# A change to a kernel

A Trainium2 kernel in Tile. Each change is traced through the code before it is run; then its result is given, and at the end why.

## The inputs

The reference program's inputs, by name, type and shape:

~~~text
x: float32 [1, 384, 192, 192]
L0_conv_w_qkv: float32 [1152, 384]
L0_conv_b_qkv: float32 [1152]
L0_conv_w_dw: float32 [1152, 1, 3, 3]
L0_conv_b_dw: float32 [1152]
L0_conv_w_proj: float32 [384, 384]
L0_conv_b_proj: float32 [384]
L0_conv_temperature: float32 [8, 1, 1]
L0_conv_a1: float32 [1]
L0_conv_a2: float32 [1]
L0_conv_a3: float32 [1]
L0_conv_a4: float32 [1]
L1_conv_w0: float32 [384, 1, 13, 13]
L1_conv_w1: float32 [384, 1, 5, 5]
L1_conv_w2: float32 [384, 1, 7, 7]
L1_conv_w3: float32 [384, 1, 5, 5]
L1_conv_w4: float32 [384, 1, 3, 3]
L1_conv_w5: float32 [384, 1, 3, 3]
L1_conv_w6: float32 [384, 1, 3, 3]
L1_conv_bn0: float32 [4, 384]
L1_conv_bn1: float32 [4, 384]
L1_conv_bn2: float32 [4, 384]
L1_conv_bn3: float32 [4, 384]
L1_conv_bn4: float32 [4, 384]
L1_conv_bn5: float32 [4, 384]
L1_conv_bn6: float32 [4, 384]
~~~

## The kernel

This version passes the check below. Parts that the changes do not touch are left out, as marked.

~~~python
from contextlib import ExitStack
import concourse.bass as bass
import concourse.tile as tile
from concourse import mybir
from concourse._compat import with_exitstack
F32 = mybir.dt.float32
AF = mybir.ActivationFunctionType
ALU = mybir.AluOpType
AX = mybir.AxisListType
PSUM = bass.MemoryType.PSUM
DRAM = bass.MemoryType.DRAM
P = 128
C = 384
NJ = C // P
H = W = 192
HW = H * W
HS = WS = 96
NG = 32
HEADS = 8
CH = C // HEADS
NPR = HEADS // 2
P2 = 2 * CH
KEEP = (CH // 2, CH * 2 // 3, CH * 3 // 4, CH * 4 // 5)
BRANCHES = ((5, 1), (7, 1), (5, 2), (3, 3), (3, 4), (3, 5))
K0 = 13
PAD = K0 // 2
NS = 112
UQ = 4
MR = H // UQ
BR, BC = 8, 16
NT, NBQ = H // BR, W // BC
NQ = MR + 3
NGR = 5
CC = 8
NE = 4
ME = MR // NE
TE = NT // NE
WP = W + 16
ZS = 24 * BC
NL = P2 // NJ
PLACES = [
# ... lines 42 to 46 left out
def tile_attn_then_large_kernel_conv(ctx: ExitStack, tc: tile.TileContext, a: dict, out: bass.AP):
    nc = tc.nc
    x = a["x"]
    const = ctx.enter_context(tc.tile_pool(name="const", bufs=1))
    dram = ctx.enter_context(tc.tile_pool(name="dram", bufs=1, space=DRAM))
    sums = dram.tile([C, HS * WS], F32, name="sums")
    pds = [dram.tile([2, P, HS // 2 * WS], F32, name=f"pd{j}") for j in range(NJ)]
    zds = [dram.tile([P, UQ * 32, ZS], F32, name=f"zd{j}") for j in range(NJ)]
    KX = BC - 1 + K0 + 32 - K0
    wfd = dram.tile([C, KX * K0], F32, name="wfd")
    ident = const.tile([P, P], F32, name="ident")
    CG = C // NG
    MORE = [-P * (j + 1) % CG for j in range(2)]
    gm = const.tile([P, NJ, NG], F32, name="gm")
    gmt = const.tile([NG, C + 2 * P], F32, name="gmt")
    shift = const.tile([P, NJ], F32, name="shift")
    def rsqrt(pool, v, eps, name):
        shape = list(v.shape)
        ve = pool.tile(shape, F32, name=f"{name}_ve")
        nc.vector.tensor_scalar(ve, v, eps, None, ALU.add)
        r = pool.tile(shape, F32, name=f"{name}_r")
# ... lines 68 to 70 left out
        t = pool.tile(shape, F32, name=f"{name}_t")
# ... lines 72 to 76 left out
    def group_stats(pool, psum, mv, name, gw, terms, outs, apart=False):
        ks = [k for k, _ in terms]
        own = slice(ks[0], ks[-1] + 1)
        nk = mv.shape[1]
        def mean_of(r):
            ps = psum.tile([NG, 1], F32, tag="gs", name=f"{name}_ps")
            for k in ks:
                nc.tensor.matmul(ps, lhsT=gw[k], rhs=r[:, k, 0:1], start=(k == ks[0]), stop=(k == ks[-1]))
            return ps
        ps = mean_of(mv)
        mean = pool.tile([NG, 1], F32, name=f"{name}_mean")
        yield
        nc.vector.tensor_copy(mean, ps)
        yield
        pb = psum.tile([P, nk, 1], F32, tag="gs", name=f"{name}_pb")
        for k, j in terms:
            nc.tensor.matmul(pb[:, k], lhsT=gmt[:, j * P : (j + 1) * P], rhs=mean, start=True, stop=True)
        s = pool.tile([P, nk, 1], F32, name=f"{name}_s")
        if apart:
            yield
        nc.vector.tensor_sub(s[:, own], mv[:, own, 0:1], pb[:, own])
        nc.vector.tensor_mul(s[:, own], s[:, own], s[:, own])
        nc.vector.tensor_add(s[:, own], s[:, own], mv[:, own, 1:2])
        yield
        if not apart:
            yield
        pv = mean_of(s)
        var = pool.tile([NG, 1], F32, name=f"{name}_var")
        if apart:
            yield
        nc.vector.tensor_copy(var, pv)
        r = yield from rsqrt(pool, var, 1e-5, name)
        sb = pool.tile([NG, 2], F32, name=f"{name}_sb")
        nc.vector.tensor_copy(sb[:, 0:1], r)
        nc.vector.scalar_tensor_tensor(sb[:, 1:2], mean, -1.0, r, ALU.mult, ALU.mult)
        yield
        if not apart:
            yield
        pc = psum.tile([P, NJ, 2], F32, tag="gs", name=f"{name}_pc")
        for j in outs:
            nc.tensor.matmul(pc[:, j], lhsT=gmt[:, j * P : (j + 1) * P], rhs=sb, start=True, stop=True)
        return pc
    def in_one(gen):
        while True:
            try:
                next(gen)
            except StopIteration as e:
                return e.value
    R = 4
    NB = HS // R
    SR = 2
    ctx_x = ExitStack()
    ax = ctx_x.enter_context(tc.tile_pool(name="ax", bufs=4, side="right"))
    xts = {}
    def load(B, sb):
        row0 = (B % NB * R + sb * SR) * 2
        xt = ax.tile([P, NJ, 2 * SR * W], F32, tag="xt", name=f"xt_{B}_{sb}")
        nc.sync.dma_start(
            out=xt,
            in_=x[:, row0 * W : (row0 + 2 * SR) * W].rearrange("(j p) n -> p j n", p=P),
        )
        xts[B, sb] = xt
    gn0 = const.tile([P, NJ, 2], F32, name="gn0")
    mv0 = const.tile([P, NJ, 2], F32, name="mv0")
    mvx = const.tile([P, 7, 2], F32, name="mvx")
    BY_ACT = (4, 7, 10, 13, 16, 19)
    PART = len(BY_ACT) * R / HS
    PARTS = (1 - PART, PART)
    terms = [(0, NJ), (1, 0), (2, 0), (3, NJ + 1), (4, 1), (5, 1), (6, 2)]
    ctx_v, ctx_a, ctx_qk = ExitStack(), ExitStack(), ExitStack()
    vpool = ctx_v.enter_context(tc.tile_pool(name="vpool", bufs=1))
    v = vpool.tile([P, NJ, HS, WS], F32, name="v")
    ssq = vpool.tile([P, 2 * NJ, NB], F32, name="ssq")
    bd = vpool.tile([P, NPR, P], F32, name="bd")
    aq = ctx_a.enter_context(tc.tile_pool(name="aq", bufs=1))
    NM = 3 * NJ
    nqk = 2 * NJ
    bq = aq.tile([P, NM], F32, name="bq")
    wd = aq.tile([P, NM, 9], F32, name="wd")
    bdw = aq.tile([P, NM], F32, name="bdw")
    wqk = aq.tile([P, NJ, 2 * C], F32, name="wqk")
    wqkv = a["wqkvT"].rearrange("(j p) o -> p j o", p=P)
    gps = ctx_a.enter_context(tc.tile_pool(name="gram", bufs=1, space=PSUM))
    gram = gps.tile([2 * CH, NPR, 2 * CH], F32, name="gram")
    qkvps = ctx_a.enter_context(tc.tile_pool(name="qkvps", bufs=2, space=PSUM))
    free = v.rearrange("p j h w -> p (j h w)")
    ZQ = 32 * NJ // NB
    FB = R * 2 * W
    HB = FB // 2
    NKEEP = 2
    EARLY = [(B, m) for B in range(6) for m in range(NJ)]
    LATE = 2
    o = 3 * ZQ * K0 * BC + 7 * BC
    kept = {}
    for j in range(2):
        for b in range(EARLY[-1][0] + 1 - NKEEP):
            kept[j, b] = free[:, o : o + FB]
            o += FB
    halves = [t[:, HB:] for t in kept.values()]
    begun = {}
    o_spare = o
    for key in EARLY:
        if halves and key[0] >= NKEEP:
            begun[key] = halves.pop(0)
        else:
            begun[key] = free[:, o : o + HB]
            o += HB
    spares = []
# ... lines 185 to 190 left out
    def halved(t):
        return t.rearrange("p (r w) -> p r w", r=SR)
    filled = []
    def fill(B, m, sb):
        if sb == 0 and (B, m) in begun:
            ps = qkvps.tile([P, SR, 512], F32, tag="qkv", name="qkv")
            nc.scalar.copy(ps[:, :, : 2 * W], halved(begun[B, m]))
            filled.append(ps)
    summed = set()
    def in_first(B, sb, j):
        return j < 2 if B < NKEEP else sb * NJ + j < 4
    def sum_up(t, xs, B, sb, j):
        xv = xs.rearrange("p (r y w x) -> p r y w x", r=SR, y=2, x=2)
        nc.gpsimd.tensor_add(t, xv[:, :, 0, :, 0], xv[:, :, 0, :, 1])
        nc.gpsimd.tensor_add(t, t, xv[:, :, 1, :, 0])
        nc.gpsimd.tensor_add(t, t, xv[:, :, 1, :, 1])
        o = (B % NB * R + sb * SR) * WS
        nc.gpsimd.dma_start(
            out=sums[j * P : (j + 1) * P, o : o + SR * WS], in_=t.rearrange("p r w -> p (r w)")
        )
        summed.add((B, sb, j))
    ctx_m = ExitStack()
    ctx_m.enter_context(tc.manual_schedule())
    with (
        tc.tile_pool(name="s1", bufs=1) as s1,
        tc.tile_pool(name="sx", bufs=1) as sx,
        tc.tile_pool(name="s_ps", bufs=2, space=PSUM) as s_ps,
    ):
        bn = s1.tile([P, NJ, 4, 7], F32, name="bn")
# ... lines 220 to 225 left out
        FX = NKEEP * FB
        NX = (HW - FX) // FB
        NS0 = 2 * 2 * 2
        ring += [sx.tile([P, FB], F32, name=f"xs{n}") for n in range(5)]
        stats = s1.tile([P, NJ, NS0 + NX * (FB // 512), 6], F32, name="stats")
        wf = s1.tile([P, NJ, KX, K0], F32, name="wf")
        nc.gpsimd.memset(wf, 0.0)
        wbs = []
        for i, (k, _) in enumerate(((K0, 1),) + BRANCHES):
            wb = s1.tile([P, NJ, k, k], F32, name=f"wb{i}")
            nc.gpsimd.dma_start(
                out=wb.rearrange("p j a b -> p j (a b)"), in_=a[f"w{i}"].rearrange("(j p) s -> p j s", p=P)
            )
            wbs.append(wb)
        xss, waiting = {}, list(range(NJ * NX))
        def load_blocks():
            while waiting:
                n = waiting[0]
                j, b = divmod(n, NX)
                if (j, b) in kept:
                    xs = kept[j, b]
                elif ring:
                    xs = ring.pop(0)
                else:
                    return
                eng = nc.scalar if n < 8 else nc.gpsimd if n % 2 == 1 else nc.sync
                eng.dma_start(out=xs, in_=x[j * P : (j + 1) * P, FX + b * FB : FX + (b + 1) * FB])
                xss[waiting.pop(0)] = xs
                if len(xss) == 2:
                    yield
        loading = load_blocks()
        next(loading)
        scale = in_one(rsqrt(s1, bn[:, :, 3, :], 1e-5, "bn"))
        nc.vector.tensor_mul(scale, scale, bn[:, :, 0, :])
        sh = s1.tile([P, NJ, 7], F32, name="sh")
        nc.vector.tensor_mul(sh, bn[:, :, 2, :], scale)
        nc.vector.tensor_sub(sh, bn[:, :, 1, :], sh)
        nc.vector.tensor_reduce(shift, sh, AX.X, ALU.add)
        assert next(loading, loading) is loading
        nc.gpsimd.dma_start(out=gm, in_=a["gm"].rearrange("(j p) g -> p j g", p=P))
        nc.gpsimd.dma_start(out=gmt[:, :C], in_=a["gmt"])
        nc.gpsimd.dma_start(out=ident, in_=a["ident"])
        nc.gpsimd.dma_start(out=bq[:, :nqk], in_=a["b_qkv"][:, :nqk])
        nc.gpsimd.dma_start(
            out=wd[:, :nqk], in_=a["w_dw"][: nqk * P].rearrange("(m p) t -> p m t", p=P)
        )
        nc.gpsimd.dma_start(out=bdw[:, :nqk], in_=a["b_dw"][:, :nqk])
        gwt = s1.tile([P, 2 * NJ - 2, NG], F32, name="gw")
        gw = []
        for j in range(2):
            e = stats[:, j].rearrange("p n s -> p (n s)")
            gw += [e[:, -3 * NG : -2 * NG], gwt[:, 2 * j], gwt[:, 2 * j + 1]]
        gw.append(gm[:, 2])
        def merge():
            c0 = BC - 1
            for j in range(NJ):
                nc.gpsimd.tensor_scalar(wf[:, j, c0 : c0 + K0, :], wbs[0][:, j], scale[:, j, 0:1], None, ALU.mult)
                yield
                for i, (k, r) in enumerate(BRANCHES):
                    o = PAD - r * (k - 1) // 2
                    n = r * (k - 1) + 1
                    zv = wf[:, j, c0 + o : c0 + o + n : r, o : o + n : r]
                    wb = wbs[i + 1][:, j]
                    nc.gpsimd.tensor_scalar(wb, wb, scale[:, j, i + 1 : i + 2], None, ALU.mult)
                    nc.gpsimd.tensor_add(zv, zv, wb)
                    yield
                if j > 0:
                    continue
                for jj in range(2):
                    g = P * (jj + 1) // CG
                    nc.gpsimd.memset(gw[3 * jj], 0.0)
                    nc.gpsimd.memset(gw[3 * jj][:, g : g + 1], MORE[jj] / P / CG)
                    for q, part in enumerate(PARTS):
                        nc.gpsimd.tensor_scalar(gw[3 * jj + 1 + q], gm[:, jj], part, None, ALU.mult)
                    yield
                    k = P * (jj + 1) - 1
                    nc.gpsimd.tensor_copy(
                        gmt[:, C + jj * P : C + (jj + 1) * P], gmt[:, k : k + 1].to_broadcast([NG, P])
                    )
                    yield
        merging = merge()
        def sum_one():
            if early_sums:
                t, B, sb, j = early_sums.pop(0)
                o = NJ * HS * WS - (len(early_sums) % 2 + 1) * SR * WS
                sum_up(free[:, o : o + SR * WS].rearrange("p (r w) -> p r w", r=SR), t, B, sb, j)
        def rows_stats(n):
            xt = xts[n // 2, n % 2]
            for j in range(NJ):
                nc.vector.bn_stats(stats[:, j, 2 * n, :], xt[:, j, :512])
                nc.vector.bn_stats(stats[:, j, 2 * n + 1, :], xt[:, j, 512:])
        def ready(B, sb, j):
            t = xts[B, sb][:, j] if B < NKEEP else kept[j, B - NKEEP][:, :HB]
            nc.scalar.activation(t, t, AF.Identity, bias=gn0[:, j, 1:2], scale=gn0[:, j, 0:1])
            early_sums.append((t, B, sb, j))
            pieces[B, sb, j] = t
        def multiply(B, m, js, ps=None):
            start = ps is None
            if start:
                ps = qkvps.tile([P, SR, 512], F32, tag="qkv", name="qkv")
            for r in range(SR):
                for j in js:
                    nc.tensor.matmul(
                        ps[:, r, : 2 * W],
                        lhsT=wqk[:, j, m * P : (m + 1) * P],
                        rhs=pieces[B, 0, j][:, r * 2 * W : (r + 1) * 2 * W],
                        start=(start and j == js[0]),
                        stop=(j == js[-1]),
                        skip_group_check=not start,
                    )
            return ps
        def put_by(B, m, ps):
            nc.scalar.copy(halved(begun[B, m]), ps[:, :, : 2 * W])
        def first_chunk():
            pc = yield from group_stats(s1, s_ps, mvx, "ga", gw, terms[:3], (0,), True)
            yield
            nc.vector.tensor_copy(gn0[:, 0], pc[:, 0])
            yield
            blocks = sorted({B for B, _ in EARLY if B >= NKEEP})
            ready(blocks[0], 0, 0)
            for B, m in EARLY:
                if B < NKEEP:
                    continue
                ps = multiply(B, m, (0,))
                if m == 0 and B + 1 in blocks:
                    ready(B + 1, 0, 0)
                if m > 0 and B - NKEEP < 2 * NKEEP // (NJ - 1) and m < NJ:
                    n = (B - NKEEP) * (NJ - 1) + m - 1
                    ready(n // 2, n % 2, 0)
                put_by(B, m, ps)
                yield
                yield
        def early():
            pc = yield from group_stats(s1, s_ps, mvx, "ge", gw, terms[1:6], (1,), True)
            yield
            nc.vector.tensor_copy(gn0[:, 1], pc[:, 1])
            ready(0, 0, 1)
            for n, (B, m) in enumerate(EARLY):
                if m == 0 and B < EARLY[-1][0]:
                    ready(B + 1, 0, 1)
                ps = multiply(B, m, (0, 1)) if B < NKEEP else multiply(B, m, (1,), filled.pop(0))
                if n + 1 == NKEEP * NJ:
                    fill(*EARLY[n + 1], 0)
                if n == len(EARLY) - 1:
                    yield True
                put_by(B, m, ps)
                if NKEEP * NJ - 1 <= n < len(EARLY) - 2:
                    fill(*EARLY[n + 2], 0)
                if n < NKEEP:
                    ready(n, 1, 1)
                if n >= len(EARLY) - LATE - 1:
                    yield True
        def normalize(B, sb, j):
            xt = xts[B, sb]
            nc.scalar.activation(xt[:, j], xt[:, j], AF.Identity, bias=gn0[:, j, 1:2], scale=gn0[:, j, 0:1])
        early_sums, pieces = [], {}
        begin, first = first_chunk(), early()
        going = False
        pivot = s1.tile([P, 2, 2], F32, name="pivot")
        acc = s1.tile([P, 2, len(BY_ACT), 2], F32, name="acc")
        done = [NS0] * NJ
        for n in range(NJ * NX):
            if n in (1, 3, 5, 7):
                rows_stats(n // 2)
            j, b = divmod(n, NX)
            xt = xss.pop(n)
            if j < 2 and b in BY_ACT:
                sums2 = acc[:, j, BY_ACT.index(b)]
                nc.scalar.activation(xt, xt, AF.Identity, bias=pivot[:, j, 0:1], accum_out=sums2[:, 0:1])
                nc.scalar.activation(xt, xt, AF.Square, accum_out=sums2[:, 1:2])
            else:
                for q in range(FB // 512):
                    nc.vector.bn_stats(stats[:, j, done[j], :], xt[:, q * 512 : (q + 1) * 512])
                    done[j] += 1
                    if j == 1:
                        next(begin, None)
                    if j == 2 and not going:
                        going = next(first)
                if j < 2 and b == 0:
                    nc.vector.bn_aggr(pivot[:, j], stats[:, j, NS0 : done[j]].rearrange("p n s -> p (n s)"))
                    nc.vector.tensor_scalar(pivot[:, j, 0:1], pivot[:, j, 0:1], -1.0, None, ALU.mult)
            if (j, b) not in kept:
                ring.append(xt)
            for _ in load_blocks():
                pass
            next(merging, None)
            if going and n % 2 == 1:
                sum_one()
            if j < 2 and b == NX - 16:
                w = P * (j + 1)
                nc.scalar.dma_start(
                    out=spares[j], in_=x[w : w + MORE[j], :].rearrange("c (k n) -> (c k) n", k=P // MORE[j])
                )
                nc.scalar.dma_start(out=wqk[:, j, :C], in_=wqkv[:, j, :C])
            if j < 2 and b == NX - 6:
                k = HW * MORE[j] // P // 384
                sy = stats[:, j, -k:]
                for q in range(k):
                    nc.vector.bn_stats(sy[:, q, :], spares[j][:, q * 384 : (q + 1) * 384])
                nc.vector.bn_aggr(mvx[:, 3 * j, :], sy.rearrange("p n s -> p (n s)"))
            if b == NX - 1:
                nc.vector.bn_aggr(
                    mvx[:, (1, 4, 6)[j], :], stats[:, j, : done[j]].rearrange("p n s -> p (n s)")
                )
                if j < 2:
                    m = mvx[:, 3 * j + 2, :]
                    nc.vector.tensor_reduce(m, acc[:, j].rearrange("p n s -> p s n"), AX.X, ALU.add)
                    nc.vector.tensor_scalar(m, m, 1.0 / len(BY_ACT) / FB, None, ALU.mult)
                    t = s1.tile([P, 1], F32, name=f"sq{j}")
                    nc.vector.tensor_mul(t, m[:, 0:1], m[:, 0:1])
                    nc.vector.tensor_sub(m[:, 1:2], m[:, 1:2], t)
                    nc.vector.tensor_sub(m[:, 0:1], m[:, 0:1], pivot[:, j, 0:1])
        nc.sync.dma_start(out=wqk[:, 2, :C], in_=wqkv[:, 2, :C])
        nc.sync.dma_start(out=wqk[:, :, C:], in_=wqkv[:, :, C : 2 * C])
        nc.sync.dma_start(
            out=wfd.rearrange("(j p) s -> p j s", p=P), in_=wf.rearrange("p j x y -> p j (x y)")
        )
        last = group_stats(s1, s_ps, mvx, "g0", gw, terms[4:], (2,))
        for _ in range(5):
            next(last)
        next(first)
        pc = in_one(last)
        nc.vector.tensor_copy(gn0[:, 2:], pc[:, 2:])
        normalize(0, 0, 2)
        next(first)
        fill(0, 0, 0)
        normalize(0, 1, 2)
        next(first)
        assert next(first, first) is first
    mv1 = const.tile([P, NJ, 2], F32, name="mv1")
    pre = const.tile([P, NJ, 2], F32, name="pre")
    bpj = const.tile([P, NJ], F32, name="bpj")
    quarter = const.tile([P, NJ], F32, name="quarter")
    ctx_l1 = ExitStack()
    with ctx_v:
        NEG = -(2.0**127)
        a2 = ctx_a.enter_context(tc.tile_pool(name="a2", bufs=1))
        aw = ctx_a.enter_context(tc.tile_pool(name="aw", bufs=1))
        a1 = ctx_qk.enter_context(tc.tile_pool(name="a1", bufs=1))
        trps = ctx_qk.enter_context(tc.tile_pool(name="trps", bufs=2, space=PSUM))
        jps = ctx_qk.enter_context(tc.tile_pool(name="jps", bufs=1, space=PSUM))
        wv = a2.tile([P, NJ, C], F32, name="wv")
        def load_v(c):
            m = nqk + c
            for q, n, ch in PLACES[c]:
                nc.sync.dma_start(out=wv[:, :, c * P + q : c * P + q + n], in_=wqkv[:, :, 2 * C + ch : 2 * C + ch + n])
                mm, p = divmod(2 * C + ch, P)
                nc.sync.dma_start(out=bq[q : q + n, m : m + 1], in_=a["b_qkv"][p : p + n, mm : mm + 1])
                nc.sync.dma_start(out=bdw[q : q + n, m : m + 1], in_=a["b_dw"][p : p + n, mm : mm + 1])
                nc.sync.dma_start(out=wd[q : q + n, m, :], in_=a["w_dw"][2 * C + ch : 2 * C + ch + n, :])
        gap = free[:, 3 * ZQ * K0 * BC : 3 * ZQ * K0 * BC + 7 * BC]
        nc.gpsimd.memset(gap, 0.0)
        def clear(n):
            j, n = divmod(n, 2 * UQ)
            u, below = divmod(n, 2)
            o, k = ((4 + u + K0) * BC, 7 - u) if below else (0, 4 + u)
            zd = zds[j]
            nc.gpsimd.dma_start(
                out=bass.AP(
                    zd.tensor, zd.offset + u * 32 * ZS + o, [[UQ * 32 * ZS, P], [ZS, 32], [1, k * BC]]
                ),
                in_=gap[:, : k * BC].unsqueeze(1).to_broadcast([P, 32, k * BC]),
            )
        pool_t = []
        for m in range(NM):
            pt = (a1 if m < 2 * NJ else a2).tile([P, R + 2, WS + 2], F32, name=f"pooled{m}")
# ... lines 492 to 495 left out
        def rows(b):
            k0 = 1 if b == 0 else 0
            return k0, R - k0, R - k0 + (1 if b == NB - 1 else 0)
        accs = {}
        def normalize(B, sb, j):
            if B < NKEEP and j < 2 or B == 0:
                return
            xt = xts[B, sb]
            nc.scalar.activation(xt[:, j], xt[:, j], AF.Identity, bias=gn0[:, j, 1:2], scale=gn0[:, j, 0:1])
        def add_up(B, sb, j):
            if in_first(B % NB, sb, j) == (B < NB) and (B, sb, j) not in summed:
                t = aw.tile([P, SR, WS], F32, tag="sum", name="sum", bufs=2)
                sum_up(t, xts[B, sb][:, j], B, sb, j)
        def project(B, m, sb):
# ... lines 510 to 512 left out
            else:
                ps = qkvps.tile([P, SR, 512], F32, tag="qkv", name="qkv")
# ... lines 515 to 527 left out
        def pool(m, sb, ps):
            mx = aw.tile([P, SR, WS], F32, tag="mx", name="mx", bufs=2)
            nc.vector.tensor_reduce(
                mx,
                ps[:, :, : 2 * W].rearrange("p r (y w x) -> p r w y x", y=2, x=2),
                AX.XY,
                ALU.max,
            )
            k = 2 + sb * SR
            nc.scalar.activation(
                pool_t[m][:, k : k + SR, 1 : 1 + WS], mx, AF.Identity, bias=bq[:, m : m + 1]
            )
        def begin(b, m):
# ... lines 541 to 544 left out
            else:
                acc = a1.tile([P, R + 1, WS], F32, name=f"acc_{b}_{m}", tag="acc", bufs=8)
# ... lines 547 to 568 left out
        def end(b, m):
            if m < 2 * NJ:
                na = rows(b)[2]
                junk = jps.tile([P, R + 1, WS], F32, name=f"junk_{b}_{m}", tag="junk")
                nc.scalar.activation(
                    junk[:, :na], accs[b, m][:, :na], AF.Square, accum_out=ssq[:, m, b : b + 1]
                )
            if b < NB - 1:
                pt = pool_t[m]
                nc.scalar.copy(pt[:, 0:2, 1 : 1 + WS], pt[:, R : R + 2, 1 : 1 + WS])
        def turn(b, i):
            n = min(P, rows(b)[2] * WS - i * P)
            qk = []
            for s in range(2):
                ps = trps.tile([P, C], F32, tag="tr", name="tr")
                for j in range(NJ):
                    acc = accs[b, s * NJ + j].rearrange("p r w -> p (r w)")
                    nc.tensor.transpose(ps[:n, j * P : (j + 1) * P], acc[:, i * P : i * P + n], ident)
                t = a1.tile([P, C], F32, tag=f"qk{s}", name=f"qk{s}")
                nc.scalar.copy(t[:n], ps[:n])
                qk.append(t)
            return qk, n, (b, i) == (0, 0), (b, i) == (NB - 1, chunks(NB - 1) - 1)
        def chunks(b):
            return -(-rows(b)[2] * WS // P)
        def add_gram(qk, n, first, last):
            for pr in range(NPR):
                cols = slice(pr * 2 * CH, (pr + 1) * 2 * CH)
                nc.tensor.matmul(
                    gram[:, pr, :],
                    lhsT=qk[0][:n, cols],
                    rhs=qk[1][:n, cols],
                    start=(first and pr == 0),
                    stop=(last and pr == NPR - 1),
                    skip_group_check=True,
                )
# ... lines 604 to 629 left out
        def attend(c1, c_ps):
            half = c1.tile([P2, 2], F32, name="half")
            nc.sync.dma_start(out=half, in_=a["half"])
            shid = c1.tile([P, 3 * P], F32, name="shid")
            nc.sync.dma_start(out=shid, in_=a["shid"])
            temp = c1.tile([P2, NPR], F32, name="temp")
# ... lines 636 to 641 left out
            gain = c1.tile([P2, len(KEEP)], F32, name="gain")
# ... lines 643 to 645 left out
            wide = c1.tile([P2, NPR, P], F32, name="wide")
            nc.gpsimd.memset(wide, 0.0)
            nc.gpsimd.memset(bd, 0.0)
            some = [c1.tile([P2, NPR, 8], F32, name=f"some{n}") for n in range(2)]
# ... lines 650 to 652 left out
            ss = c1.tile([P, 2 * NJ], F32, name="ss")
# ... lines 654 to 656 left out
            rn = c1.tile([P, 2 * NJ], F32, name="rn")
# ... lines 658 to 660 left out
            t = c1.tile([P, 2 * NJ], F32, name="rnt")
# ... lines 662 to 667 left out
            rb = c1.tile([P, NJ, P2], F32, name="rb")
# ... lines 669 to 671 left out
            rkp = c_ps.tile([P2, C], F32, name="rkp", tag="att")
            for j in range(NJ):
                nc.tensor.matmul(rkp[:, j * P : (j + 1) * P], lhsT=rb[:, j], rhs=ident, start=True, stop=True)
            rqp = c_ps.tile([P2, NPR], F32, name="rqp", tag="att")
# ... lines 676 to 686 left out
            rk = c1.tile([P2, NPR, P2], F32, name="rk")
            nc.scalar.copy(rk.rearrange("p a b -> p (a b)"), rkp)
            yield
            rqt = c1.tile([P2, NPR], F32, name="rqt")
            nc.vector.tensor_copy(rqt, rqp)
            gs = c1.tile([P2, NPR, P2], F32, name="gs")
            nc.vector.tensor_mul(gs, gram, rk)
            yield
            s = c1.tile([P2, NPR, CH], F32, name="s")
# ... lines 696 to 702 left out
            mx = c1.tile([P2, NPR], F32, name="mxs")
            nc.vector.tensor_reduce(mx, s, AX.X, ALU.max)
            e = c1.tile([P2, NPR, CH], F32, name="e")
# ... lines 706 to 708 left out
            at = c1.tile([P2, NPR, CH], F32, name="at")
            def soft(i, left):
                me = c1.tile([P2, NPR, CH], F32, name=f"me{i}")
                nc.vector.scalar_tensor_tensor(me, left, NEG, e, ALU.is_equal, ALU.mult)
                zs = c1.tile([P2, NPR], F32, name=f"zs{i}")
# ... lines 714 to 725 left out
            top = c1.tile([P2, NPR, 8], F32, name="top")
            for i, kk in enumerate(KEEP):
                while taken < kk:
                    n = min(8, kk - taken)
                    rest = c1.tile([P2, NPR, CH], F32, name=f"left{i}_{taken}")
# ... lines 731 to 738 left out
                    left, taken = rest, taken + n
                yield from soft(i, left)
            def places(pr):
                if pr == NJ:
                    return [(0, P2, 0)]
                return [(q, n, ch - pr * P2) for q, n, ch in PLACES[pr][:-1]]
            for pr in range(NPR):
                for q, n, o in places(pr):
                    for h in range(2):
                        lo, hi = max(o, h * CH), min(o + n, (h + 1) * CH)
                        if lo < hi:
                            nc.vector.tensor_scalar(
                                wide[:, pr, q + lo - o : q + hi - o],
                                at[:, pr, lo - h * CH : hi - h * CH],
                                half[:, h : h + 1],
                                None,
                                ALU.mult,
                            )
                yield
            yield
            for pr in range(NPR):
                bp = c_ps.tile([P, P2], F32, name=f"bdp{pr}", tag="att")
                k = P if pr < NJ else P2
                nc.tensor.matmul(bp[:k], lhsT=wide[:, pr, :k], rhs=ident[:P2, :P2], start=True, stop=True)
                yield
                for q, n, o in places(pr):
                    nc.scalar.copy(bd[:k, pr, q : q + n], bp[:k, o : o + n])
                yield
        late = {}
        def at(step, f, *args):
            late.setdefault(step, []).append((f, args))
        turned = []
        def turn_next(b, i):
            turned.append(turn(b, i))
        def gram_next():
            add_gram(*turned.pop(0))
        attention = []
        def begin_attention():
            ctx_qk.close()
            c1 = ctx_qk.enter_context(tc.tile_pool(name="c1", bufs=1))
            c_ps = ctx_qk.enter_context(tc.tile_pool(name="c_ps", bufs=2, space=PSUM))
            attention.append(attend(c1, c_ps))
        turns = [m + s * NJ for m in range(NJ) for s in range(2)] + [2 * NJ + m for m in range(NJ)]
        steps = [
            (B, u, turns[(2 * NJ if B >= NB else 0) + u // 2], u % 2)
            for B in range(2 * NB)
            for u in range(2 * NJ if B >= NB else 4 * NJ)
        ]
        with ctx_m:
            for sb in range(2):
                for j in range(NJ):
                    normalize(0, sb, j)
                    add_up(0, sb, j)
            for s, (B, u, m, sb) in enumerate(steps):
                b = B % NB
                if u == 0 and 1 <= B < 2 * NB - 1:
                    for i in range(2):
                        load(B + 1, i)
                for f, args in late.pop(s, ()):
                    f(*args)
                if attention:
                    next(attention[0], None)
                ps = project(B, m, sb)
                if s + 1 < len(steps):
                    n = steps[s + 1]
                    fill(n[0], n[2], n[3])
                pool(m, sb, ps)
                if B < NB and u == 4:
                    clear(b)
                if B < NB and u == 8:
                    strip(b)
                if 8 <= s < 8 + NJ:
                    load_v(s - 8)
                if B + 1 < 2 * NB:
                    ahead = (u - 6,) if B < NB else (2 * u - 6, 2 * u - 5)
                    for n in ahead:
                        if 0 <= n < 2 * NJ:
                            normalize(B + 1, *divmod(n, NJ))
                            at(s + 1, add_up, B + 1, *divmod(n, NJ))
                if sb == 1:
                    at(s + 1, begin, b, m)
                    for h in range(2):
                        at(s + 2 + h, taps, b, m, h)
                    at(s + 4, end, b, m)
                    if m == 2 * NJ - 1:
                        for i in range(chunks(b)):
                            at(s + 4 + i, turn_next, b, i)
                            at(s + 5 + i, gram_next)
                        if b == NB - 1:
# ... lines 828 to 835 left out
        RB = 4
        NBK = RB * WS
        NBB = HS // RB
        b2 = ctx_v.enter_context(tc.tile_pool(name="b2", bufs=1))
        wp = b2.tile([P, NJ, C], F32, name="wp")
        stats_s = b2.tile([P, NJ, NBB, 6], F32, name="stats_s")
        smj = {}
        def load_sum(n):
            i, b = divmod(n, NBB)
            smj[n] = b2.tile([P, NBK], F32, tag="smj", name=f"smj_{n}", bufs=5)
            nc.sync.dma_start(out=smj[n], in_=sums[i * P : (i + 1) * P, b * NBK : (b + 1) * NBK])
        with (
            tc.tile_pool(name="bx", bufs=3) as bx,
            tc.tile_pool(name="bg", bufs=3) as bg,
            tc.tile_pool(name="b1", bufs=1) as b1,
            tc.tile_pool(name="b1_ps", bufs=2, space=PSUM) as b1_ps,
        ):
            nc.sync.dma_start(out=bpj, in_=a["b_proj"])
            def load_sums(b):
                sm = bx.tile([P, NJ - 1, NBK], F32, tag="sm", name=f"sm_{b}")
                nc.sync.dma_start(
                    out=sm, in_=sums[P:, b * NBK : (b + 1) * NBK].rearrange("(j p) n -> p j n", p=P)
                )
                return sm
            def sum_stats(b):
                sm = sms.pop(0)
                for j in range(1, NJ):
                    nc.vector.bn_stats(stats_s[:, j, b, :], sm[:, j - 1])
            heads = [slice(NL * c, NL * c + NL) for c in range(NJ)]
            def of_block(c, b):
                return v[:, c, b * RB : (b + 1) * RB, :].rearrange("p r w -> p (r w)")
            def gather(b):
                hx = b1.tile([P2, NBK], F32, tag="hx", name=f"hx_{b}", bufs=3)
                for c, p in enumerate(heads):
                    nc.gpsimd.tensor_copy(hx[p], of_block(c, b)[p])
                return hx
            with tc.manual_schedule():
                t = b1.tile([P, NJ], F32, name="t")
                nc.vector.reciprocal(t, gn0[:, :, 0])
                nc.vector.tensor_scalar(quarter, t, 0.25, None, ALU.mult)
                nc.vector.tensor_mul(t, t, gn0[:, :, 1])
                nc.vector.tensor_sub(pre[:, :, 0], bpj, t)
                nc.vector.memset(mv1, 1.0)
                d = b1.tile([P, 2, 1], F32, name="d")
                nc.vector.tensor_sub(d, mvx[:, 1:5:3, 0:1], mvx[:, 2:6:3, 0:1])
                nc.vector.tensor_mul(d, d, d)
                nc.vector.tensor_scalar(d, d, PART * (1 - PART), None, ALU.mult)
                for q, part in enumerate(PARTS):
                    nc.vector.scalar_tensor_tensor(d, mvx[:, q + 1 : q + 5 : 3, 1:2], part, d, ALU.mult, ALU.add)
                nc.vector.tensor_copy(mv0[:, :2, 1:2], d)
                nc.vector.tensor_copy(mv0[:, 2, 1:2], mvx[:, 6, 1:2])
                hxs = [gather(b) for b in range(2)]
                sms = [load_sums(b) for b in range(2)]
                for c in range(NJ):
                    for q, n, ch in PLACES[c]:
                        nc.sync.dma_start(out=wp[q : q + n, c, :], in_=a["wprojT"][ch : ch + n, :])
                for b in range(NBB):
                    if b + 2 < NBB:
                        hxs.append(gather(b + 2))
                    if b >= 2:
                        sum_stats(b - 2)
                        sms.append(load_sums(b))
                    pss = []
                    for c in range(NPR):
                        k = P if c < NJ else P2
                        ps = b1_ps.tile([P, NBK], F32, tag=f"av{c}", name="av")
                        nc.tensor.matmul(
                            ps[:k],
                            lhsT=bd[:k, c, :k],
                            rhs=of_block(c, b) if c < NJ else hxs.pop(0),
                            start=True,
                            stop=True,
                        )
                        pss.append(ps)
                    for c in range(NJ):
                        nc.scalar.activation(of_block(c, b), pss[c], AF.Gelu)
                    g = bg.tile([P2, NBK], F32, tag="gx", name=f"gx_{b}")
                    nc.scalar.activation(g, pss[NJ][:P2], AF.Gelu)
                    for c, p in enumerate(heads):
                        if c == 0:
                            nc.scalar.copy(of_block(c, b)[p], g[p])
                        else:
                            nc.vector.tensor_copy(of_block(c, b)[p], g[p])
                for b in range(NBB - 2, NBB):
# ... lines 920 to 922 left out
        NK = C // CC
        KK = P // CC
        l1 = ctx_l1.enter_context(tc.tile_pool(name="l1", bufs=1, side="right"))
        l1a = ctx_l1.enter_context(tc.tile_pool(name="l1a", bufs=1, side="right"))
        d1 = ctx_l1.enter_context(tc.tile_pool(name="d1", bufs=1, side="right"))
        d_ps = ctx_l1.enter_context(tc.tile_pool(name="d_ps", bufs=1, space=PSUM))
        l_ps = ctx_l1.enter_context(tc.tile_pool(name="l_ps", bufs=4, space=PSUM))
        par = l1.tile([P, KK, NJ, 2], F32, name="par")
        edge = l1.tile([P, 2, KK, NJ, 2], F32, name="edge")
        cb = l1.tile([P, C], F32, name="cb")
        xn, xp = [], []
        def patches(pool, i):
            t = pool.tile([P, ME + 1, WP], F32, name=f"xn{i}")
            nc.gpsimd.memset(t[:, :, :PAD], 0.0)
            nc.gpsimd.memset(t[:, :, PAD + W :], 0.0)
            xn.append(t)
            t = pool.tile([P, CC, NQ, NBQ], F32, name=f"xp{i}")
            xp.append(t)
        def xn_of(k):
            return xn[max(0, k - 1) % 2]
        patches(l1, 0)
        mask = l1.tile([P, UQ, BC], F32, name="mask")
        nc.vector.tensor_copy(mask, ident.rearrange("p (u c) -> p u c", u=UQ)[:, :, PAD : PAD + BC])
        sdb = l1.tile([P, C], F32, name="sdb")
        inside = d1.tile([P, 2], F32, name="inside")
# ... lines 948 to 952 left out
        of = d1.tile([P, KK], F32, name="of")
        nc.vector.tensor_reduce(of, idv, AX.X, ALU.add)
        nth = d1.tile([P, CC], F32, name="nth")
        nc.vector.tensor_reduce(nth, ident.rearrange("p (k c) -> p c k", c=CC), AX.X, ALU.add)
        spread = d1.tile([P, UQ, CC, NE], F32, name="spread")
# ... lines 958 to 960 left out
        def derive(i, stats):
            mvs = d1.tile([P, 2], F32, name="mvs", tag="mvs")
            nc.vector.bn_aggr(mvs, stats_s[:, i].rearrange("p n s -> p (n s)"))
            t = d1.tile([P, 1], F32, name="t", tag="t")
# ... lines 965 to 967 left out
            mvt = d1.tile([P, 2], F32, name="mvt", tag="mvt")
# ... lines 969 to 979 left out
            chp = d1.tile([P, nj, 2], F32, name="chp", tag="chp")
            nc.vector.tensor_copy(chp, pc[:, own])
            sd = d1.tile([P, nj], F32, name="sd", tag="sd")
            nc.vector.reciprocal(sd, chp[:, :, 0])
            mean = d1.tile([P, nj], F32, name="mean", tag="mean")
# ... lines 985 to 987 left out
            dd = d1.tile([P, KK, nj * 2], F32, name="dd", tag="dd")
# ... lines 989 to 993 left out
            sv = d1.tile([P, 2, nj, P], F32, name="sv", tag="sv")
# ... lines 995 to 998 left out
            pp = d_ps.tile([P, KK, nj * 2], F32, tag="gs", name=f"pp{i}")
# ... lines 1000 to 1007 left out
            ps = d_ps.tile([P, 2, nj, P], F32, tag="gs", name=f"shp{i}")
# ... lines 1009 to 1023 left out
        def rotate(kind, k, turn, shape, n):
            pool, bufs = (l1a, 1) if turn % n == 0 else (pools["more"], n - 1)
            return pool.tile(shape, F32, tag=kind, name=f"{kind}_{k}", bufs=bufs)
# ... lines 1027 to 1061 left out
        def load_taps(k, eng=nc.sync, n=CC):
            wt = taps[k] = rotate("wt", k, k, [P, CC, ZS], 3)
            j, kk = divmod(k, KK)
            for c in range(0, CC, n):
                c0 = kk * CC + c
                eng.dma_start(out=wt[:, c : c + n], in_=zds[j][c0 : c0 + n].rearrange("c p z -> p c z"))
                yield
        def patch(k, lo=0, hi=CC):
            for c in range(lo, hi):
                cc = k * CC + c
                w = taps[k][:, c, 10 * BC : 14 * BC]
                nc.vector.scalar_tensor_tensor(
                    w, mask.rearrange("p u x -> p (u x)"), sdb[:, cc : cc + 1], w, ALU.mult, ALU.add
                )
        def residual(k, eng=nc.gpsimd, n=ME + 1):
            for m0 in range(0, ME + 1, n):
                m1 = min(m0 + n, ME + 1)
                rv = raws[k][:, m0:m1].rearrange("p m (w x) -> p (m w) x", x=2)
                uv = ups[k][:, m0:m1].rearrange("p m w -> p (m w)")
                eng.tensor_add(rv, rv, uv.unsqueeze(2).to_broadcast([P, (m1 - m0) * WS, 2]))
                yield
        def normalize1(k, i):
            j, kk = divmod(k, KK)
            raw, t = raws[k], xn_of(k)
            m0, m1, pr = ((1, ME, par), (0, 1, edge[:, 0]), (ME, ME + 1, edge[:, 1]))[i]
            nc.scalar.activation(
                t[:, m0:m1, PAD : PAD + W],
                raw[:, m0:m1],
                AF.Identity,
                bias=pr[:, kk, j, 1:2],
                scale=pr[:, kk, j, 0:1],
            )
# ... lines 1094 to 1107 left out
        def convolve(k, c, co):
            wt, d = taps[k], xp[k % 2]
            ps = l_ps.tile([P, NT, NBQ], F32, tag="conv", name="conv")
# ... lines 1111 to 1122 left out
        def finish(k, co, lo, n=TE, engines=(nc.gpsimd,)):
            o = lo.tile([P, TE, 2, W], F32, tag="o", name=f"o_{k}")
# ... lines 1125 to 1143 left out
        def all_of(gen):
            for _ in gen:
                pass
        running = []
        def advance():
            for g in list(running):
                if next(g, running) is running:
                    running.remove(g)
        with (
            tc.tile_pool(name="by", bufs=3) as by,
            tc.tile_pool(name="b2_ps", bufs=3, space=PSUM) as b2_ps,
        ):
            stats1 = l1.tile([P, NJ, NBB, 6], F32, name="stats_t")
            with tc.manual_schedule():
                for n in range(NJ * NBB):
# ... lines 1159 to 1164 left out
                    ps = b2_ps.tile([P, NBK], F32, tag="pj", name="pj")
# ... lines 1166 to 1173 left out
                    pj = by.tile([P, 2, RB // 2, WS], F32, tag="pjs", name="pjs", bufs=6)
# ... lines 1175 to 1180 left out
                    t = by.tile([P, NBK], F32, tag="cell", name="cell", bufs=1)
# ... lines 1182 to 1223 left out
    with (
        tc.tile_pool(name="l2", bufs=1) as l2,
        tc.tile_pool(name="more", bufs=1) as more,
        tc.tile_pool(name="lo", bufs=2) as lo,
    ):
        pools["more"] = more
        with tc.manual_schedule():
# ... lines 1231 to 1234 left out
            for k in range(NK):
# ... lines 1236 to 1240 left out
                co = lo.tile([P, CC, NT, NBQ], F32, tag="co", name=f"co_{k}")
# ... lines 1242 to 1260 left out
def kernel(**inputs):
# ... lines 1262 to 1264 left out
    def get(name):
        return np.asarray(inputs[name])
# ... lines 1267 to 1294 left out
    for name, v in arrays.items():
        aps[name] = nc.dram_tensor(f"in_{name}", v.shape, mybir.dt.from_np(v.dtype), kind="ExternalInput").ap()
    out = nc.dram_tensor("out_0", (C, H, W), F32, kind="ExternalOutput").ap()
# ... lines 1298 to 1302 left out
~~~

## The check

Each version is built for the chip and then run in the instruction-level simulator with its race detector on. The run must end, and the outputs must be finite and agree with the reference within bounds. A version can fail by a data race, a semaphore race, a deadlock, NaN or inf, wrong values, a read of memory that it has not written, or a refusal by the build. The simulator fills memory that was never written with NaN and refuses most reads of bytes that still belong to an earlier tile. Tile gives a tile its slot at its first write; tiles of one tag take their slots in the order in which the code first writes them, while other ready work may be reordered; a deadlock over slots is found when the kernel is built. The race detector takes semaphore waits and drains, with what follows from them, as order. Queue order serves between TensorE's matmuls and transposes, except in the row-tile case below; on another engine it does not order a compute instruction's write after an earlier compute instruction's read, whatever the distance. It also counts as data races, when nothing orders them, two engines on one PSUM bank and 32-partition quadrant, reads included; two matmuls from different row tiles of one tiling mode into one bank and quadrant; and two Pool instructions in which different Q7 cores both read or both write the same 16 partitions, the cores being counted from each operand's start partition. A wait on an engine's compute instruction covers its earlier compute instructions. Most reads of SBUF or PSUM bytes last written under another tensor's name are refused, padding included.

## Change 1, to the kernel above

~~~diff
--- before.py
+++ after.py
@@ -138,11 +138,10 @@
         xts[B, sb] = xt
     gn0 = const.tile([P, NJ, 2], F32, name="gn0")
     mv0 = const.tile([P, NJ, 2], F32, name="mv0")
-    mvx = const.tile([P, 7, 2], F32, name="mvx")
-    BY_ACT = (4, 7, 10, 13, 16, 19)
-    PART = len(BY_ACT) * R / HS
-    PARTS = (1 - PART, PART)
-    terms = [(0, NJ), (1, 0), (2, 0), (3, NJ + 1), (4, 1), (5, 1), (6, 2)]
+    mvx = const.tile([P, 4 * NJ, 2], F32, name="mvx")
+    BY_ACT = ((4, 7, 10, 13, 16, 19),) * 2 + ((1, 7),)
+    PARTS = [(1 - (len(bs) + 1) * R / HS, R / HS, len(bs) * R / HS) for bs in BY_ACT]
+    terms = [(4 * j + q, j if q else NJ + j) for j in range(NJ) for q in range(j // 2, 4)]
     ctx_v, ctx_a, ctx_qk = ExitStack(), ExitStack(), ExitStack()
     vpool = ctx_v.enter_context(tc.tile_pool(name="vpool", bufs=1))
     v = vpool.tile([P, NJ, HS, WS], F32, name="v")
@@ -270,12 +269,15 @@
             out=wd[:, :nqk], in_=a["w_dw"][: nqk * P].rearrange("(m p) t -> p m t", p=P)
         )
         nc.gpsimd.dma_start(out=bdw[:, :nqk], in_=a["b_dw"][:, :nqk])
-        gwt = s1.tile([P, 2 * NJ - 2, NG], F32, name="gw")
-        gw = []
-        for j in range(2):
+        gwt = s1.tile([P, 2, NG], F32, name="gw")
+        e = bn.rearrange("p j q i -> p (j q i)")
+        gw = [gwt[:, 0], gwt[:, 1], e[:, :NG], e[:, NG : 2 * NG]]
+        for j in range(NJ):
             e = stats[:, j].rearrange("p n s -> p (n s)")
-            gw += [e[:, -3 * NG : -2 * NG], gwt[:, 2 * j], gwt[:, 2 * j + 1]]
-        gw.append(gm[:, 2])
+            gw += [e[:, -36 - n * NG : -36 - (n - 1) * NG] for n in (1, 2)] if j < 2 else [e[:, -NG:]]
+        o = NJ * HS * WS - 2 * SR * WS
+        gw += [free[:, o - n * NG : o - (n - 1) * NG] for n in (1, 2)]
+        gw = dict(zip((k for k, _ in terms), gw))
         def merge():
             c0 = BC - 1
             for j in range(NJ):
@@ -291,13 +293,13 @@
                     yield
                 if j > 0:
                     continue
+                for k, jj in terms:
+                    if jj < NJ:
+                        nc.gpsimd.tensor_scalar(gw[k], gm[:, jj], PARTS[jj][k % 4 - 1], None, ALU.mult)
                 for jj in range(2):
                     g = P * (jj + 1) // CG
-                    nc.gpsimd.memset(gw[3 * jj], 0.0)
-                    nc.gpsimd.memset(gw[3 * jj][:, g : g + 1], MORE[jj] / P / CG)
-                    for q, part in enumerate(PARTS):
-                        nc.gpsimd.tensor_scalar(gw[3 * jj + 1 + q], gm[:, jj], part, None, ALU.mult)
-                    yield
+                    nc.gpsimd.memset(gw[4 * jj], 0.0)
+                    nc.gpsimd.memset(gw[4 * jj][:, g : g + 1], MORE[jj] / P / CG)
                     k = P * (jj + 1) - 1
                     nc.gpsimd.tensor_copy(
                         gmt[:, C + jj * P : C + (jj + 1) * P], gmt[:, k : k + 1].to_broadcast([NG, P])
@@ -337,7 +339,7 @@
         def put_by(B, m, ps):
             nc.scalar.copy(halved(begun[B, m]), ps[:, :, : 2 * W])
         def first_chunk():
-            pc = yield from group_stats(s1, s_ps, mvx, "ga", gw, terms[:3], (0,), True)
+            pc = yield from group_stats(s1, s_ps, mvx, "ga", gw, terms[:4], (0,), True)
             yield
             nc.vector.tensor_copy(gn0[:, 0], pc[:, 0])
             yield
@@ -356,7 +358,7 @@
                 yield
                 yield
         def early():
-            pc = yield from group_stats(s1, s_ps, mvx, "ge", gw, terms[1:6], (1,), True)
+            pc = yield from group_stats(s1, s_ps, mvx, "ge", gw, terms[1:8], (1,), True)
             yield
             nc.vector.tensor_copy(gn0[:, 1], pc[:, 1])
             ready(0, 0, 1)
@@ -381,16 +383,29 @@
         early_sums, pieces = [], {}
         begin, first = first_chunk(), early()
         going = False
-        pivot = s1.tile([P, 2, 2], F32, name="pivot")
-        acc = s1.tile([P, 2, len(BY_ACT), 2], F32, name="acc")
+        pivot = s1.tile([P, NJ, 2], F32, name="pivot")
+        acc = s1.tile([P, NJ, len(BY_ACT[0]), 2], F32, name="acc")
+        def aggregate(j, q, n0, n1):
+            nc.vector.bn_aggr(mvx[:, 4 * j + q], stats[:, j, n0:n1].rearrange("p n s -> p (n s)"))
         done = [NS0] * NJ
         for n in range(NJ * NX):
             if n in (1, 3, 5, 7):
                 rows_stats(n // 2)
             j, b = divmod(n, NX)
             xt = xss.pop(n)
-            if j < 2 and b in BY_ACT:
-                sums2 = acc[:, j, BY_ACT.index(b)]
+            if b == NX - 1:
+                n0 = done[j]
+                aggregate(j, 1, 0, n0)
+                na = len(BY_ACT[j])
+                m = mvx[:, 4 * j + 3, :]
+                nc.vector.tensor_reduce(m, acc[:, j, :na].rearrange("p n s -> p s n"), AX.X, ALU.add)
+                nc.vector.tensor_scalar(m, m, 1.0 / na / FB, None, ALU.mult)
+                t = s1.tile([P, 1], F32, name="sq")
+                nc.vector.tensor_mul(t, m[:, 0:1], m[:, 0:1])
+                nc.vector.tensor_sub(m[:, 1:2], m[:, 1:2], t)
+                nc.vector.tensor_sub(m[:, 0:1], m[:, 0:1], pivot[:, j, 0:1])
+            if b in BY_ACT[j]:
+                sums2 = acc[:, j, BY_ACT[j].index(b)]
                 nc.scalar.activation(xt, xt, AF.Identity, bias=pivot[:, j, 0:1], accum_out=sums2[:, 0:1])
                 nc.scalar.activation(xt, xt, AF.Square, accum_out=sums2[:, 1:2])
             else:
@@ -401,7 +416,7 @@
                         next(begin, None)
                     if j == 2 and not going:
                         going = next(first)
-                if j < 2 and b == 0:
+                if b == 0:
                     nc.vector.bn_aggr(pivot[:, j], stats[:, j, NS0 : done[j]].rearrange("p n s -> p (n s)"))
                     nc.vector.tensor_scalar(pivot[:, j, 0:1], pivot[:, j, 0:1], -1.0, None, ALU.mult)
             if (j, b) not in kept:
@@ -422,25 +437,15 @@
                 sy = stats[:, j, -k:]
                 for q in range(k):
                     nc.vector.bn_stats(sy[:, q, :], spares[j][:, q * 384 : (q + 1) * 384])
-                nc.vector.bn_aggr(mvx[:, 3 * j, :], sy.rearrange("p n s -> p (n s)"))
+                nc.vector.bn_aggr(mvx[:, 4 * j, :], sy.rearrange("p n s -> p (n s)"))
             if b == NX - 1:
-                nc.vector.bn_aggr(
-                    mvx[:, (1, 4, 6)[j], :], stats[:, j, : done[j]].rearrange("p n s -> p (n s)")
-                )
-                if j < 2:
-                    m = mvx[:, 3 * j + 2, :]
-                    nc.vector.tensor_reduce(m, acc[:, j].rearrange("p n s -> p s n"), AX.X, ALU.add)
-                    nc.vector.tensor_scalar(m, m, 1.0 / len(BY_ACT) / FB, None, ALU.mult)
-                    t = s1.tile([P, 1], F32, name=f"sq{j}")
-                    nc.vector.tensor_mul(t, m[:, 0:1], m[:, 0:1])
-                    nc.vector.tensor_sub(m[:, 1:2], m[:, 1:2], t)
-                    nc.vector.tensor_sub(m[:, 0:1], m[:, 0:1], pivot[:, j, 0:1])
+                aggregate(j, 2, n0, done[j])
         nc.sync.dma_start(out=wqk[:, 2, :C], in_=wqkv[:, 2, :C])
         nc.sync.dma_start(out=wqk[:, :, C:], in_=wqkv[:, :, C : 2 * C])
         nc.sync.dma_start(
             out=wfd.rearrange("(j p) s -> p j s", p=P), in_=wf.rearrange("p j x y -> p j (x y)")
         )
-        last = group_stats(s1, s_ps, mvx, "g0", gw, terms[4:], (2,))
+        last = group_stats(s1, s_ps, mvx, "g0", gw, terms[5:], (2,))
         for _ in range(5):
             next(last)
         next(first)
@@ -452,6 +457,7 @@
         normalize(0, 1, 2)
         next(first)
         assert next(first, first) is first
+        assert next(begin, begin) is begin
     mv1 = const.tile([P, NJ, 2], F32, name="mv1")
     pre = const.tile([P, NJ, 2], F32, name="pre")
     bpj = const.tile([P, NJ], F32, name="bpj")
@@ -772,6 +778,28 @@
             turned.append(turn(b, i))
         def gram_next():
             add_gram(*turned.pop(0))
+        def input_variance():
+            mv = mvx.rearrange("p (j q) s -> p j q s", q=4)
+            d = aw.tile([P, NJ, 2], F32, name="d")
+            d2 = aw.tile([P, NJ, 2], F32, name="d2")
+            e = aw.tile([P, NJ, 1], F32, name="e")
+            mean1 = mv[:, :, 1:2, 0]
+            yield nc.vector.tensor_sub(d, mv[:, :, 2:4, 0], mean1.to_broadcast([P, NJ, 2]))
+            yield nc.vector.tensor_mul(d2, d, d)
+            for js in (slice(0, 2), slice(2, NJ)):
+                p = PARTS[js.start]
+                var = mv0[:, js, 1:2]
+                yield nc.vector.tensor_scalar(e[:, js], d[:, js, 0:1], p[1], None, ALU.mult)
+                yield nc.vector.scalar_tensor_tensor(
+                    e[:, js], d[:, js, 1:2], p[2], e[:, js], ALU.mult, ALU.add
+                )
+                yield nc.vector.tensor_mul(e[:, js], e[:, js], e[:, js])
+                yield nc.vector.scalar_tensor_tensor(
+                    var, mv[:, js, 1:2, 1], p[0], e[:, js], ALU.mult, ALU.subtract
+                )
+                for q in range(2):
+                    for t in (mv[:, js, 2 + q : 3 + q, 1], d2[:, js, q : q + 1]):
+                        yield nc.vector.scalar_tensor_tensor(var, t, p[1 + q], var, ALU.mult, ALU.add)
         attention = []
         def begin_attention():
             ctx_qk.close()
@@ -785,6 +813,9 @@
             for u in range(2 * NJ if B >= NB else 4 * NJ)
         ]
         with ctx_m:
+            variance = input_variance()
+            for s in range(2 * NJ * 3 + 1):
+                at(len(steps) // 4 + s, next, variance, None)
             for sb in range(2):
                 for j in range(NJ):
                     normalize(0, sb, j)
@@ -876,14 +907,6 @@
                 nc.vector.tensor_mul(t, t, gn0[:, :, 1])
                 nc.vector.tensor_sub(pre[:, :, 0], bpj, t)
                 nc.vector.memset(mv1, 1.0)
-                d = b1.tile([P, 2, 1], F32, name="d")
-                nc.vector.tensor_sub(d, mvx[:, 1:5:3, 0:1], mvx[:, 2:6:3, 0:1])
-                nc.vector.tensor_mul(d, d, d)
-                nc.vector.tensor_scalar(d, d, PART * (1 - PART), None, ALU.mult)
-                for q, part in enumerate(PARTS):
-                    nc.vector.scalar_tensor_tensor(d, mvx[:, q + 1 : q + 5 : 3, 1:2], part, d, ALU.mult, ALU.add)
-                nc.vector.tensor_copy(mv0[:, :2, 1:2], d)
-                nc.vector.tensor_copy(mv0[:, 2, 1:2], mvx[:, 6, 1:2])
                 hxs = [gather(b) for b in range(2)]
                 sms = [load_sums(b) for b in range(2)]
                 for c in range(NJ):
~~~

### Trace

1. The hunks, in order.
 - `mvx` grows from 7 to 12 slots; `BY_ACT` becomes per-chunk, and `PARTS` and `terms` are rebuilt.
 - `gw` becomes a dict over `gwt`, `bn`, the tails of `stats` and two strips of `free`.
 - `merge` fills the `gw` entries with new indices and fewer yields.
 - `first_chunk` takes `terms[:4]`, `early` takes `terms[1:8]`.
 - `pivot` and `acc` get a third chunk; `aggregate` is new; the ACT means move to the start of the `b == NX - 1` trip, which now fills slots `4j+1`, `4j+3` and later `4j+2`.
 - The pivot is computed for every `j`.
 - The final aggregate block shrinks, and `last` takes `terms[5:]`.
 - An assert says that `begin` is exhausted.
 - `input_variance` is added in `aw` and scheduled through `at`; the old variance code in `b1` is removed.

2. Constants. `FB` = 4·2·192 = 1536, `FX` = 3072, `NX` = (36864 − 3072)/1536 = 22, `NS0` = 8. `stats` holds 8 + 22·3 = 74 records of 6, which is 444 floats per chunk. Chunks 0 and 1 send 16 blocks to VectorE, so `done` ends at 8 + 48 = 56 (336 floats). Chunk 2 sends 20, so it ends at 68 (408 floats).

3. `terms`. `range(j // 2, 4)` gives q = 0..3 for j = 0 and j = 1, and q = 1..3 for j = 2. The keys are 0,1,2,3, 4,5,6,7, 9,10,11: eleven terms, with key 8 absent. The `gw` list has 4 (`gwt` and `bn`) + 2 + 2 + 1 (`stats`) + 2 (`free`) = 11 entries, so the zip pairs exactly.

4. Do the `stats` tails collide with live records? For j < 2 the strips are floats 376..408 and 344..376. The records end at 336. `MORE` is 4 and 8, so `sy` has k = 3 or 6 records and starts at 426 or 408. For j = 2 the strip is 412..444 and the records end at 408. No collision.

5. Does `bn` as scratch lose parameters? `bn` has 84 floats and the strips take 0..64. The reads of `bn` for `scale` and `sh` come before `merging = merge()` in program order, and the writes are to the same tile, so the write-after-read is tracked. Closed by `nc.vector.tensor_sub(sh, bn[:, :, 1, :], sh)`, which stands before them.

6. Do the `free` strips collide? `o` = 27648 − 384 = 27264, giving 27232..27264 and 27200..27232. `sum_one` writes from 27264 upward. `kept` ends at 2608 + 8·1536 = 14896, and `begun` takes 10 halves more, ending at 22576. The lines that place `spares` and the first `ring` are left out; what is printed does not reach 27200.

7. Does `merge` write each weight before its use? The first `yield`s cover the `BRANCHES`, then the `terms` loop emits every scaled weight. `PARTS[jj][k % 4 - 1]` is reached only for `jj < NJ`, hence q ≥ 1, index 0..2. Slots 0 and 4 get their memsets. This happens around n = 7, and the first matmul reader runs at j == 1, n ≥ 22. Closed.

8. Block fractions. Chunk 0: 17/24, 1/24, 6/24. Slot 1 covers the two first row blocks plus 15 VectorE blocks, which is 17 blocks; slot 2 covers the last block; slot 3 covers six. Chunk 2: 21/24, 1/24, 2/24, with 2 + 19 blocks in slot 1. All sums are 1.

9. Who writes `mvx`? Slot `4j` is written only by `nc.vector.bn_aggr(mvx[:, 4 * j, :], ...)` under `if j < 2`, so slots 0 and 4. `aggregate(j, 1, ...)`, `aggregate(j, 2, ...)` and `m = mvx[:, 4 * j + 3, :]` write 1,2,3, 5,6,7, 9,10,11. Slot 8 has no printed writer. Does anything read it?

10. `group_stats` first call: `ks` = 0..3, `own` = slice(0, 4), all written by n = 21. Second: `ks` = 1..7, `own` = slice(1, 8), all written before j == 2. Both are contiguous, and both close.

11. Third call, `terms[5:]`: `ks` = 5,6,7,9,10,11. The line `own = slice(ks[0], ks[-1] + 1)` gives slice(5, 12), which contains 8. Then `nc.vector.tensor_sub(s[:, own], mv[:, own, 0:1], pb[:, own])` reads `mvx[:, 8, 0]`, which nobody wrote, and `pb[:, 8]`. The loop `for k, j in terms: nc.tensor.matmul(pb[:, k], ...)` skips 8, so that PSUM column of the new tile is unwritten too. The later `tensor_add` reads `mv[:, 8, 1:2]` as well. In the kernel before the change `terms[4:]` had keys 4,5,6, so the slice had no hole.

12. Is the hole's value ever consumed? `mean_of(s)` walks only `ks`, so `s[:, 8]` does not enter `var`, and the real numbers stay right. The bad access is the VectorE read itself, made unconditionally when `for _ in range(5): next(last)` runs. The simulator holds NaN at the SBUF bytes of slot 8, since `const` has bufs=1 and `mvx` stays for the whole kernel. The subtraction reads these and produces NaN in `s[:, 8]`.

13. Could `pb` column 8 hold an older tile's data? The `gs` slots have had tiles of 1, 12 and 6 columns; the earlier `pb` tiles were written only at columns 0..3 and 1..7. So column 8 was not written by them. Either way it is not this tile's data.

14. `begin` exhausted? Sixteen VectorE blocks of chunk 1 give 48 calls. `group_stats` with `apart` yields 6 times plus those of `rsqrt` (left out), then 2, then 12·2 = 24: 32 plus the unseen few. Plausible; not decisive.

15. `input_variance` reads slots q = 1..3 only: `mv[:, :, 2:4, 0]` and `mean1` from q = 1, all written. It yields 2 + 2·(4 + 4) = 18 times, and 19 calls are scheduled. `mv0[:, js, 1:2]` is written before it is accumulated. The formula is the sum of part·(var + d²) minus the squared mean of d, which is correct.

16. Weighing. The arithmetic, the scratch strips and the order hold as printed. The one fault is certain on every schedule: the third `group_stats` reads slot 8 of `mvx` and column 8 of `pb`, neither written. It is met before any output is made. The NaN in `s[:, 8]` is its consequence, so a report as NaN on the way is the alternative label. The forecast is a refused read of unwritten memory.

Verdict before the run: it reads memory that it has not written, or goes out of bounds (chance of passing: 6 in 100).

### Result

The version read memory that it had not written, or went out of bounds.

~~~text
RuntimeError: Attempt to read data for sbuf tensor mvx_77 (id: 12) accessed memory that's partially uninitialized
~~~

## Trying a fix

Steps 9 and 11 found this fault. The sbuf tensor `mvx_77` of the message is `mvx`; its uninitialized part is slot 8, inside slice(5, 12). Column 8 of `pb` is equally unwritten. A repair can skip both; splitting `own` into runs of present keys does so in one place.

~~~diff
--- before.py
+++ after.py
@@ -77,5 +77,7 @@
     def group_stats(pool, psum, mv, name, gw, terms, outs, apart=False):
         ks = [k for k, _ in terms]
-        own = slice(ks[0], ks[-1] + 1)
+        los = [k for k in ks if k - 1 not in ks]
+        his = [k + 1 for k in ks if k + 1 not in ks]
+        owns = [slice(lo, hi) for lo, hi in zip(los, his)]
         nk = mv.shape[1]
         def mean_of(r):
@@ -95,7 +97,8 @@
         if apart:
             yield
-        nc.vector.tensor_sub(s[:, own], mv[:, own, 0:1], pb[:, own])
-        nc.vector.tensor_mul(s[:, own], s[:, own], s[:, own])
-        nc.vector.tensor_add(s[:, own], s[:, own], mv[:, own, 1:2])
+        for own in owns:
+            nc.vector.tensor_sub(s[:, own], mv[:, own, 0:1], pb[:, own])
+            nc.vector.tensor_mul(s[:, own], s[:, own], s[:, own])
+            nc.vector.tensor_add(s[:, own], s[:, own], mv[:, own, 1:2])
         yield
         if not apart:
~~~

The third call now works on slices 5:8 and 9:12, all written in `mvx` and `pb`; `mean_of(s)` reads exactly those slots. The first two calls keep one slice each, and no yield or tile is added. `input_variance` never reads slot 8. What remains is what the stop hid: the scratch strips of `free` beside the left-out `ring` lines, and the later variance steps. Passing is the likelier outcome. Chance of passing: 85 in 100.

The patched version passed the check.

The run confirms the cause: with only the three `own` lines split into runs, the refusal is gone; the patched version was not run on a chip. The patch cures the fault, since slot 8 is no longer read. `mvx` and `pb` were mended together, so `pb` was not tested alone. It gives up the single three-instruction pass of the last call. Keys without a hole in `terms` would also do, but `input_variance` groups the slots by `q=4`.

## Why change 1 failed

The rule comes from the check: most reads of bytes never written are refused, even where the result is thrown away. A slice from the first key to the last is safe only while every slot in it has been written, in each operand that is read; a missing key does harm where nothing else writes its slot. Before the change `terms[4:]` had keys 4, 5, 6, and that protected the three lines.

By the code, only the checker objects: `mean_of(s)` walks `ks`, so `s[:, 8]` would be discarded on a chip (not run).

The trace in hindsight. The forecast was right, by the right cause; step 11 decided it, with step 9 showing that slot 8 has no writer.

Step 12 is false at "The subtraction reads these and produces NaN": the run stopped at the refused read of `mvx_77`, so no NaN came of it. Step 16 repeats this in "The NaN in `s[:, 8]` is its consequence".

The `pb` column 8 of step 11 is a second unwritten operand of the same instruction, not named by the message; the patched version skips it with the same slices. Steps 6 and 14 rested partly on left-out lines (`spares`, first `ring`, `rsqrt`). The patched version keeps the strips of step 6 and the assertion of step 14, and it passed.

To carry over. When a list of keys is renumbered and code elsewhere turns its first and last key into a slice, check that each slot in the slice, one without a key included, is written in every operand before it is read.
